# A change to a kernel

A Trainium2 kernel in raw Bass. Each change is traced through the code before it is run; then its result is given, and at the end why.

## The inputs

From the reference program:

~~~python
kernel_name = 'mk_flamingo_gated_d2_seqx_r4_ec4d10'
~~~

The reference program's inputs, by name, type and shape:

~~~text
x: float32 [4, 1024, 256]
ctx_1024: float32 [4, 77, 256]
mask_BxSxS2_bk0: bool [4, 1024, 77]
mask_1x1xSxS2_bk0: bool [1, 1, 1024, 77]
g_xattn: float32 [2]
g_ffn: float32 [2]
L0_xattn_Wq: float32 [256, 256]
L0_xattn_Wk: float32 [256, 256]
L0_xattn_Wv: float32 [256, 256]
L0_ffn_A: float32 [6, 100, 16]
L0_ffn_B: float32 [6, 16, 256]
L0_ffn_w_gate: float32 [256, 6]
L0_ffn_wt_w: float32 [256, 256]
L0_ffn_wt_b: float32 [256]
L0_ffn_wd_w: float32 [256, 256]
L0_ffn_wd_b: float32 [256]
L0_ffn_scale: float32 [1]
L1_xattn_Wv: float32 [16, 16]
L1_xattn_Wk: float32 [16, 16]
L1_xattn_Wq: float32 [16, 16]
L1_xattn_Wo: float32 [256, 256]
L1_xattn_bo: float32 [256]
L1_ffn_g_info: float32 [12, 2, 256]
L1_ffn_W_qkv: float32 [256, 768]
L1_ffn_W_proj: float32 [256, 256]
L1_ffn_b_proj: float32 [256]
~~~

## The kernel

This version passes the check below. Parts that the changes do not touch are left out, as marked.

~~~python
from contextlib import ExitStack
import numpy as np
import concourse.bass as bass
from concourse import mybir
F32 = mybir.dt.float32
BF16 = mybir.dt.bfloat16
U8 = mybir.dt.uint8
ALU = mybir.AluOpType
ACT = mybir.ActivationFunctionType
AX = mybir.AxisListType.X
B, S, C = 4, 1024, 256
KX = 77
# ... lines 13 to 15 left out
P = 128
# ... lines 17 to 20 left out
UNITS = B * 4
# ... lines 22 to 27 left out
def build_program(nc, ins, out):
    ctx = ExitStack()
    with ctx:
# ... lines 31 to 48 left out
        small = sb("small", [P, 544])
# ... lines 50 to 53 left out
        at = [0]
        def w(n):
            at[0] += n
            assert at[0] <= 4608
            return W[:, at[0] - n:at[0]]
# ... lines 59 to 108 left out
        mx0 = small[0:KX, 0:4]
        nb0 = small[0:KX, 4:8]
        den0 = small[0:KX, 8:12]
        rd0 = small[0:KX, 12:16]
        graw = small[:, 16:20]
# ... lines 114 to 130 left out
        gmx = small[:, 32:64]
        eq6 = small[:, 64:256].rearrange("p (i e) -> p i e", e=E)
        gm2 = small[:, 256:288]
        wtie = small[:, 288:294]
        amx = small[:, 296:328].rearrange("p (i o) -> p i o", o=1)
        asum = small[:, 328:360].rearrange("p (i o) -> p i o", o=1)
        arec = small[:, 360:392].rearrange("p (i o) -> p i o", o=1)
        fscale = small[:, 392:393]
# ... lines 139 to 184 left out
        Mn = small[:, 464:496].bitcast(BF16).rearrange("p (u q j) -> p u q j", u=2, q=8)
        rc1 = small[:, 528:544].rearrange("p (q j) -> p q j", q=4)
# ... lines 187 to 261 left out
        mro = XNf[0:16, 1024:1152].bitcast(BF16).rearrange("p (u n) -> p u n", u=2)
# ... lines 263 to 345 left out
        s_turn = sem("turn_filled")
        s_tfree = sem("pair_free")
        s_bfree = sem("small_turn_free")
# ... lines 349 to 366 left out
        def add_tiles(n):
            for a in left[:n]:
                PROLOGUE.append(("tile", a))
                if a == 15:
                    PROLOGUE.append(("rows", 0))
            del left[:n]
        for b in range(B):
# ... lines 374 to 380 left out
            PROLOGUE.append(("register sum", b))
            add_tiles(1)
        add_tiles(2)
        assert not left
        SHIFT = 2
        ORDER = [(n + SHIFT) % 16 for n in range(16)]
        PLAN = [[("tile", n)] for n in range(32)]
        PLAN[2].insert(0, ("rows", 1))
        PLAN[18].insert(0, ("rows", 0))
        PLAN_LAST = [[] for _ in range(32)]
        PLAN_LAST[2].append(("rows", 1))
        PAIRS0 = 33
        TURNS = sum(len(x) for x in PLAN)
        SMALL = [("rows", 1), ("rows", 0)]
        def small_turn(u, what, arg):
            return 2 * u + SMALL.index((what, arg))
        USERS = [("score", n) for n in range(4 * SHIFT)]
        for u in range(UNITS):
            last = u + 1 == UNITS
            for n, s in enumerate(ORDER):
                if s >= SHIFT or not last:
                    v = u if s >= SHIFT else u + 1
                    USERS += [("score", 64 * v + 4 * s + h) for h in range(4)]
                for what, arg in (PLAN_LAST if last else PLAN)[2 * n] + (PLAN_LAST if last else PLAN)[2 * n + 1]:
                    if what != "tile":
                        USERS.append(("small", small_turn(u, what, arg)))
        PLACE = {x: i for i, x in enumerate(USERS)}
        def third_bank(what, n):
            return bank(4 + PLACE[what, n] % 3)
# ... lines 410 to 416 left out
        def _(sp):
# ... lines 418 to 427 left out
            for i, n in enumerate(("g_xattn", "g_ffn")):
# ... lines 429 to 440 left out
            sp.dma_start(fscale, ins["scale"].rearrange("(a n) -> a n", a=1).to_broadcast([P, 1])).then_inc(s_wf, 16)
# ... lines 442 to 445 left out
            for i, n in enumerate(("wv1T", "wk1T", "wq1")):
# ... lines 447 to 454 left out
            for n, p in enumerate(K_ORDER):
# ... lines 456 to 461 left out
            def load_x_stack(u):
# ... lines 463 to 465 left out
                for n, p in enumerate(Q_ORDER):
# ... lines 467 to 484 left out
            def write_qk(dst, c, filled, written):
                rows = slice(C * (c // 2), C * (c // 2) + C)
                t = slice(512 * (c % 2), 512 * (c % 2) + 512)
                sp.wait_ge(filled, c + 1)
                for a in range(3):
                    sp.dma_start(dst[a, rows, t].rearrange("(j p) n -> p j n", p=P),
# ... lines 491 to 494 left out
            def load_parts(u, j):
                for dst, parts, order in ((QST[j], QP, Q_ORDER), (KST[j], KP, K_ORDER)):
                    for n, a in enumerate(order):
# ... lines 498 to 507 left out
            def load_max_parts(u, j):
                for n, a in enumerate(QM_ORDER):
# ... lines 510 to 514 left out
                for n, a in enumerate(KM_ORDER):
# ... lines 516 to 558 left out
            def store_row(j, half, filled, n, stored):
                sp.wait_ge(filled, n)
                sp.dma_start(MR[half], mro[:, half, :]).then_inc(s_mrw[half], 16)
# ... lines 562 to 570 left out
            def sort_out(u, half):
                b, rows, j = u // 4, 64 * (u % 2), u // 2 % 2
                sp.wait_ge(s_oe2, 2 * u + half + 2)
                for h in range(4):
                    v = slice(rows + 16 * h, rows + 16 * h + 16)
# ... lines 576 to 597 left out
            def body_sp(u, j, last=False, load=True):
                store_row(j, 1, s_bfree, small_turn(u, "rows", 1) + 1, u)
# ... lines 600 to 611 left out
                if not last:
                    store_row(1 - j, 0, s_bfree, small_turn(u, "rows", 0) + 1, u + 1)
# ... lines 614 to 624 left out
            for u in range(UNITS):
                body_sp(u, u % 2, last=u + 1 == UNITS, load=u + 2 < UNITS)
# ... lines 627 to 771 left out
        def _(act):
            act.wait_ge(s_g, 32)
            act.activation(gates[:, :], graw, ACT.Tanh).then_inc(s_gt, 1)
            for n, (dst, i, rows, cols) in enumerate(
# ... lines 776 to 778 left out
                act.copy(dst, bank(i)[0:rows, 0:cols]).then_inc(s_ksc, 1)
# ... lines 780 to 789 left out
            for b in range(B):
                act.wait_ge(s_nb0, 3 * b + 3)
                act.activation(P0[:, b, :], bank(4 + 2 * (b % 2), 2)[0:KX, :], ACT.Exp, bias=nb0[:, b:b + 1],
                               scale=1.0 / 16, accum_out=den0[:, b:b + 1]).then_inc(s_e0, 1)
# ... lines 794 to 824 left out
            for c in range(NC):
                act.wait_ge(s_dl, c + 1)
                act.activation(comb[:, 4 * c:4 * c + 4, :],
                               bank(2 * (c % 2), 2).rearrange("p (i n) -> p i n", i=4), ACT.Exp,
                               scale=fscale).then_inc(s_de, 1)
# ... lines 830 to 868 left out
            for m in range(2 * UNITS):
                if m >= 2:
                    act.wait_ge(s_pv, m - 1)
                for j in range(4):
                    n = 4 * m + j
                    if j == 2 and half_in(m) is not None:
                        part_h(half_in(m), bank(2))
                    act.wait_ge(s_sc, n + 1)
                    act.activation(P1[:, m % 2, j, :], score_bank1(n)[0:KX, :], ACT.Exp,
                                   scale=0.25).then_inc(s_e1, 1)
                if m >= 1:
                    copy_out1(m - 1)
                if m + 2 < 2 * UNITS:
                    stage_rows1(m + 2)
            copy_out1(2 * UNITS - 1)
            for c in range(NC):
                act.wait_ge(s_onT, c + 1)
                if c >= 2:
                    act.wait_ge(s_wo, c - 1)
                act.copy(OnT[:, c % 2], bank(2 * (c % 2), 2).rearrange("p (j t) -> p j t", j=2)).then_inc(s_onc, 1)
            def transpose_copy(c):
                act.wait_ge(s_tr, NC * 4 + c + 1)
                act.copy(XNT3[:, :, 512 * c:512 * c + 512],
                         bank(4, 2).rearrange("p (j t) -> p j t", j=2)).then_inc(s_xt, 1)
            def copy_sums(c):
                act.wait_ge(s_sim, c + 1)
                if c >= 1:
                    act.wait_ge(s_smt, c)
                act.copy(sums, bank(0)).then_inc(s_smc, 1)
            transpose_copy(0)
            for c in range(NC):
                q = q_pair(c).rearrange("p (j t) -> p j t", j=2)
                if c + 1 < NC:
                    transpose_copy(c + 1)
                act.wait_ge(s_qp, c + 1)
                if c >= 2:
                    act.wait_ge(s_qw[c % 2], 48 * (c // 2))
                act.copy(PB2[:, c % 2, 0], q).then_inc(s_qh, 1)
                if c >= 2:
                    act.wait_ge(s_sim, c - 1)
                act.wait_ge(s_qf, c + 1)
                act.activation(Qsq[:, c % 2], Qf[:, c % 2], ACT.Square).then_inc(s_qs, 1)
                if c >= 1:
                    copy_sums(c - 1)
                act.wait_ge(s_qr, c + 1)
                act.copy(PB2[:, c % 2, 1], resQ[:, c % 2]).then_inc(s_qm, 1)
            for c in range(NC):
                act.wait_ge(s_qp, NC + 2 * c + 1)
                if c >= 2:
                    act.wait_ge(s_kw2[c % 2], 48 * (c // 2))
                else:
                    act.wait_ge(s_qw[c % 2], 48 * (NC // 2))
                act.copy(PB2[:, c % 2, 0], k_pair(c).rearrange("p (j t) -> p j t", j=2)).then_inc(s_kh, 1)
                if c == 0:
                    copy_sums(NC - 1)
                act.wait_ge(s_krs, c + 1)
                act.copy(PB2[:, c % 2, 1], resK).then_inc(s_km, 1)
                if c == 1:
                    act.wait_ge(s_smk, 2 * NC)
                    act.activation(rn2, rn2, ACT.Sqrt).then_inc(s_rp, 1)
                    act.preload_act_table_set("natural_log_exp_and_others")
            for b in range(B):
                act.wait_ge(s_rm, 2 * b + 2)
                if b >= 1:
                    act.wait_ge(s_rpt, b)
                act.activation(Pn, bank(4, 2), ACT.Exp, bias=rnm[:, b:b + 1], scale=0.25,
                               accum_out=rden[:, b:b + 1]).then_inc(s_rex, 1)
                act.wait_ge(s_rpt, b + 1)
                if b >= 1:
                    act.wait_ge(s_rv, b)
                act.copy(PnT, bank(6, 2).rearrange("p (k n) -> p k n", k=TB)).then_inc(s_rpc, 1)
            act.wait_ge(s_rv, B)
            def exps(u, s, between=lambda: None):
                act.wait_ge(s_pv2, 16 * u + s + 1)
                for h in range(4):
                    n = 4 * s + h
                    if h == 3:
                        between()
                    act.wait_ge(s_sco, 64 * u + n + 1)
                    act.activation(PR[:, s % 2, h, :], third_bank("score", 64 * u + n), ACT.Exp,
                                   scale=0.25).then_inc(s_sfree, 1)
            def copy_out2(u, half):
                act.wait_ge(s_pv2, 16 * u + 8 * half + 10)
# ... lines 952 to 959 stand in the diff
                    if s >= SHIFT:
                        exps(u, s, between)
                    elif not last:
# ... lines 963 to 968 stand in the diff
            for u in range(UNITS):
                body_act(u, last=u + 1 == UNITS)
        @block.tensor
        def _(pe):
            def keep_warm(i, n):
                for _ in range(n):
                    pe.matmul(bank(i), identB[:, :], identB[:, :].unsqueeze(1).to_broadcast([P, 4, P]),
                              start=True, stop=True)
            pe.wait_ge(s_w0, 64)
            for j in range(2):
                for i in range(2):
                    mm = pe.matmul(bank(4 + j)[:, 0:308], wk0[:, i, P * j:P * j + P], ctxT[:, i, :],
                                   start=(i == 0), stop=(i == 1))
                mm.then_inc(s_ks, 1)
            pe.wait_ge(s_ksc, 2)
            for j in range(2):
                for i in range(2):
                    mm = pe.matmul(bank(6 + j)[:, 0:308], wq0[:, i, P * j:P * j + P], kT0[:, i, :],
                                   start=(i == 0), stop=(i == 1))
                mm.then_inc(s_ks, 1)
            for n in range(2):
                for b in (2 * n, 2 * n + 1):
                    for i in range(2):
                        mm = pe.matmul(bank(4 + n)[0:KX, C * (b % 2):C * (b % 2) + C],
                                       ctxT[:, i, KX * b:KX * b + KX], wv0[:, i, :],
                                       start=(i == 0 and b % 2 == 0), stop=(i == 1), skip_group_check=True)
                mm.then_inc(s_ks, 1)
            def ln_transposes(k, then=lambda c: None):
                pe.wait_ge(s_const, 8)
                for c in range(NC):
                    pe.wait_ge(s_xn, NC * k + c + 1)
                    if NC * k + c >= 2:
                        pe.wait_ge(s_xt, NC * k + c - 1)
                    for j in range(2):
                        for i in range(4):
                            mm = pe.transpose(bank(2 * (c % 2) + j)[:, P * i:P * i + P],
                                              ln_chunk_buf(c)[:, i, P * j:P * j + P], identF[:, :])
                    mm.then_inc(s_tr, 1)
                    then(c)
            def scores0(b):
                pe.wait_ge(s_xt, 2 * b + 2)
                if b < 2:
                    pe.wait_ge(s_ksc, 6)
                else:
                    pe.wait_ge(s_e0, b - 1)
                for q in range(2):
                    for i in range(2):
                        mm = pe.matmul(bank(4 + 2 * (b % 2) + q)[0:KX, :], KW0[:, i, KX * b:KX * b + KX],
                                       XNT[:, i, S * b + 512 * q:S * b + 512 * q + 512],
                                       start=(i == 0), stop=(i == 1))
                mm.then_inc(s_s0, 1)
            ln_transposes(0, lambda c: scores0(c // 2 - 1) if c in (3, 5) else None)
            for b in range(B):
                if 2 <= b + 1 < B:
                    scores0(b + 1)
                if b == 0:
                    pe.wait_ge(s_xt, NC)
                pe.wait_ge(s_v0, b + 1)
                for g in range(4):
                    n = 4 * b + g
                    if n >= 4:
                        pe.wait_ge(s_x1, n - 3)
                    for i in range(2):
                        q = P * (2 * g + i)
                        mm = pe.matmul(bank(g)[:, C * i:C * i + C], P0[:, b, q:q + P], V0s[:, b, :],
                                       start=(i == 0), stop=True, skip_group_check=True)
                    mm.then_inc(s_o0, 1)
            pe.wait_ge(s_wf, 16 * 9)
            pe.wait_ge(s_e0, B)
            for j in range(2):
                for i in range(2):
                    mm = pe.matmul(bank(4 + j)[:, 0:NB16], wtT[:, i, P * j:P * j + P], ballT[:, i, :],
                                   start=(i == 0), stop=(i == 1))
                mm.then_inc(s_ks, 1)
            pe.wait_ge(s_ksc, 8)
            for j in range(2):
                mm = pe.matmul(bank(6)[0:97, 0:C], BWt[:, j, :], wdT[:, j, :], start=(j == 0), stop=(j == 1))
            mm.then_inc(s_ks, 1)
            pe.wait_ge(s_x1, 4 * B)
            pe.wait_ge(s_ksc, 9)
# ... lines 1049 to 1388 left out
            def take_third(what, n):
                place = PLACE[what, n]
                if place >= 3:
                    before, i = USERS[place - 3]
                    pe.wait_ge(s_sfree if before == "score" else s_bfree, i + 1)
                return third_bank(what, n)
            def max_tile(p, a, j):
# ... lines 1396 to 1401 left out
                mm.then_inc(s_turn, 1)
            def max_rows(o, half):
                pe.transpose(o[0:16, 0:P], MX[:, half].rearrange("p j q -> p (j q)"), identF[:, :]).then_inc(s_turn, 1)
# ... lines 1405 to 1422 left out
            def body_pe(u, j, loads, last=False):
                jn = 1 - j
                p = PAIRS0 + 32 * u
                def turns(entries):
                    for what, arg in entries:
                        if what == "tile":
                            max_tile(p + arg, arg, jn)
                        else:
                            o = take_third("small", small_turn(u, what, arg))
                            pe.wait_ge(s_tfree, p + 16 * (1 - arg))
                            max_rows(o, arg)
                if not last:
                    pe.wait_ge(s_mst[jn], 16 * MSTACK_DMAS * loads)
                plan = PLAN_LAST if last else PLAN
                for n, s in enumerate(ORDER):
                    us, js = (u, j) if s >= SHIFT else (u + 1, jn)
                    if s < SHIFT and last:
# ... lines 1440 to 1456 left out
                    if last:
                        project2(n)
                if last:
                    values2(u, 15, j)
            def project2(i):
                c, q = i // 4, i % 4
                n = NC + c
                if i == 0:
                    pe.wait_ge(s_tfree, PAIRS0 + 32 * (UNITS - 1))
# ... lines 1466 to 1481 left out
            for what, arg in PROLOGUE:
                if what == "register scores":
                    register_scores(arg)
                elif what == "register transposes":
                    register_transposes(arg)
                elif what == "register values":
                    register_values(arg)
                elif what == "register sum":
                    register_sum(arg)
                else:
# ... lines 1492 to 1494 left out
                    if what == "tile":
                        max_tile(n, arg, 0)
                    else:
                        o = take_pair(n)
                        pe.wait_ge(s_tfree, n)
                        max_rows(o, arg)
# ... lines 1501 to 1512 left out
            for u in range(UNITS):
                body_pe(u, u % 2, (u + 1) // 2 + 1, last=u + 1 == UNITS)
# ... lines 1515 to 1517 left out
        def _(dve):
            def ln_stats(k, before):
                for b in range(B):
                    before(b)
# ... lines 1522 to 1531 left out
            def ln_chunks(k, chunks, then):
                for c in chunks:
                    dve.wait_ge(s_rs, 2 * (B * k + c // 2) + 2)
                    if NC * k + c >= 2:
                        before = (0, NC, 2 * NC, 4 * NC)[k]
                        dve.wait_ge(s_tr, before + (2 * (c - 1) if k == 2 and c >= 2 else c - 1))
# ... lines 1538 to 1761 left out
            def keep_sums(c):
                dve.wait_ge(s_smt, c + 1)
                for kind, dst in enumerate((rn2, dt2)):
# ... lines 1765 to 1840 left out
            def register_maximum(b):
                dve.wait_ge(s_rq, b + 1)
                dve.tensor_reduce(rmx[:, b:b + 1], bank(4, 2), AX, ALU.max).then_inc(s_rm, 1)
                dve.wait_ge(s_rm, 2 * b + 1)
                dve.tensor_scalar(rnm[:, b:b + 1], rmx[:, b:b + 1], -0.25, None, ALU.mult).then_inc(s_rm, 1)
            for c in range(NC):
                k = k_pair(c).rearrange("p (j t) -> p j t", j=2)
                dve.wait_ge(s_kh, c + 1)
                dve.tensor_copy(KT[:, :, 512 * c:512 * c + 512], k)
                if c >= 1:
                    dve.wait_ge(s_kl, c)
                else:
                    dve.wait_ge(s_sim, NC)
                dve.tensor_tensor(resK, k, PB2[:, c % 2, 0], ALU.subtract).then_inc(s_krs, 1)
                if c == NC - 1:
                    register_maximum(0)
                dve.wait_ge(s_qp, NC + 2 * c + 2)
                if c == 0:
                    dve.wait_ge(s_ql, NC)
                b, t = c // 2, 4 * (c % 2)
                for g in range(4):
                    vv = dve.tensor_copy(V2[:, 4 * b + g, t:t + 4, :],
                                         bank(6, 2).rearrange("p (i n) -> p i n", i=4)[:, :, 64 * g:64 * g + 64])
                vv.then_inc(s_vf, 1)
                class_chain(c)
                if c == 5:
                    register_operands()
            assert ch[0] == CLS_DONE
            def register_masked(b):
                dve.wait_ge(s_rex, b + 1)
                dve.reciprocal(rrd[:, b:b + 1], rden[:, b:b + 1]).then_inc(s_rc2, 1)
                dve.wait_ge(s_rc2, b + 1)
                dve.wait_ge(s_rv, b + 1)
                if b >= 1:
                    dve.wait_ge(s_rsm, b)
                for j in range(2):
                    v = slice(64 * j, 64 * j + 64)
                    dve.scalar_tensor_tensor(omk[v, j].rearrange("p (g d) -> p g d", g=8),
                                             bank(6)[v, 0:P].rearrange("p (g d) -> p g d", g=8), rrd[v, b:b + 1],
                                             rmask[v].unsqueeze(2).to_broadcast([64, 8, D]), ALU.mult,
                                             ALU.mult).then_inc(s_rk, 1)
            def register_kept(b):
                dve.wait_ge(s_rsm, b + 1)
                dve.tensor_scalar(regT[:, :, b, :], bank(7)[:, 0:2 * REG].rearrange("p (j r) -> p j r", j=2), 0.5,
                                  None, ALU.mult).then_inc(s_rgn, 1)
            def turn_wait(n):
                dve.wait_ge(s_turn, n + 1)
            def reduce_tile(n, p, a):
                half, q, h = a // 16, a // 4 % 4, a % 4
                turn_wait(n)
                dve.tensor_reduce(MX[:, half, h, q:q + 1], bank(2 * ((p + 1) % 2), 2), AX, ALU.max).then_inc(s_tfree, 1)
            def rows_turn(n, o, half, free):
                turn_wait(n)
                dve.tensor_scalar(mro[:, half, :], o[0:16, 0:P], -1.0, None, ALU.mult).then_inc(free, 1)
            def invert_sums(k, half):
                dve.wait_ge(s_dd2[half], 48 * k + 16)
                dve.reciprocal(Rd2[:, half, :], Rd2[:, half, :]).then_inc(s_rc2, 1)
            n = 0
            for what, arg in PROLOGUE:
                if what == "register scores":
                    register_maximum(arg)
                elif what == "register values":
                    register_masked(arg)
                elif what == "register sum":
                    register_kept(arg)
                elif what == "tile":
                    reduce_tile(n, n, arg)
                    n += 1
                elif what == "rows":
                    dve.wait_ge(s_rq, B)
                    rows_turn(n, bank(2 * ((n + 1) % 2)), arg, s_tfree)
                    n += 1
            for i in range(LEAD):
                reduce_tile(n + i, n + i, 32 - LEAD + i)
            def body_dve(u, last=False):
                n = PAIRS0 + TURNS * u
                for what, arg in sum(PLAN_LAST if last else PLAN, []):
                    if what == "tile":
                        if arg == 24 and u >= 2 and u % 2 == 0:
                            for half in range(2):
# ... lines 1921 to 1927 stand in the diff
                    o = OT2[:, j, batches, 0:REG]
                    dve.scalar_tensor_tensor(o, o, 0.5, regT[:, j, batches, :], ALU.mult, ALU.add).then_inc(s_avg, 1)
            def x4_chunk(c):
                dve.wait_ge(s_wo, NC + c + 1)
                dve.wait_ge(s_xb, B + c // 2 + 1)
                xs = X[:, 4 * c:4 * c + 4, :]
                dve.scalar_tensor_tensor(xs, bank(2 * (c % 2), 2).rearrange("p (i n) -> p i n", i=4),
                                         gates[:, 3:4], xs, ALU.mult, ALU.add).then_inc(s_x3, 1)
            for u in range(UNITS):
                if u + 1 == UNITS:
                    dve.wait_ge(s_nd2, 4 * (B - 1))
                    average_registers(slice(0, B - 1))
                body_dve(u, last=u + 1 == UNITS)
            x4_chunk(0)
            invert_sums(UNITS // 2 - 1, 0)
            for c in range(1, 3):
                x4_chunk(c)
            dve.wait_ge(s_nd2, UNITS - 1)
            average_registers(slice(B - 1, B))
            for c in range(3, 5):
                x4_chunk(c)
            invert_sums(UNITS // 2 - 1, 1)
            for c in range(5, NC):
                x4_chunk(c)
def kernel(**inputs):
    import numpy as _np
    import concourse.bacc as _bacc
    from concourse import mybir as _mybir
    from concourse.bass_utils import run_bass_kernel_spmd as _run
    i = {k: _np.asarray(v) for k, v in inputs.items()}
    lay = {
        "x": i["x"],
        "ctxT": i["ctx_1024"].transpose(2, 0, 1).reshape(C, B * KX),
        "wk0T": i["L0_xattn_Wk"].T,
        "wq0": i["L0_xattn_Wq"],
        "wv0T": i["L0_xattn_Wv"].T,
        "mask0T": i["mask_BxSxS2_bk0"].transpose(0, 2, 1),
        "mask1T": i["mask_1x1xSxS2_bk0"][0, 0].T,
        "g_xattn": i["g_xattn"],
        "g_ffn": i["g_ffn"],
        "w_gate": i["L0_ffn_w_gate"],
        "ballT": i["L0_ffn_B"].transpose(2, 0, 1).reshape(C, E * R),
        "AT": i["L0_ffn_A"].transpose(0, 2, 1).reshape(E * R, L),
        "A1": i["L0_ffn_A"].transpose(1, 0, 2).reshape(L, E * R),
        "wtT": i["L0_ffn_wt_w"].T,
        "wt_b": i["L0_ffn_wt_b"],
        "wdT": i["L0_ffn_wd_w"].T,
        "wd_b": i["L0_ffn_wd_b"],
        "scale": i["L0_ffn_scale"],
        "wv1T": i["L1_xattn_Wv"].T,
        "wk1T": i["L1_xattn_Wk"].T,
        "wq1": i["L1_xattn_Wq"],
        "wo1T": i["L1_xattn_Wo"].T,
        "bo1": i["L1_xattn_bo"],
        "g_info": i["L1_ffn_g_info"],
        "wqkv": i["L1_ffn_W_qkv"],
        "wproj": i["L1_ffn_W_proj"],
        "bproj": i["L1_ffn_b_proj"],
    }
    nc = _bacc.Bacc("TRN2", target_bir_lowering=False, num_devices=1)
    arrays, args = {}, {}
    for name, a in lay.items():
        a = _np.ascontiguousarray(a)
        arrays[f"in_{name}"] = a
        args[name] = nc.dram_tensor(f"in_{name}", a.shape, _mybir.dt.from_np(a.dtype), kind="ExternalInput").ap()
    out = nc.dram_tensor("out_0", (B, S, C), F32, kind="ExternalOutput").ap()
    build_program(nc, args, out)
    r = _run(nc, [arrays], core_ids=[0])
    return r.results[0]["out_0"]
~~~

## The check

Each version is built for the chip and then run in the instruction-level simulator with its race detector on. The run must end, and the outputs must be finite and agree with the reference within bounds. A version can fail by a data race, a semaphore race, a deadlock, NaN or inf, wrong values, a read of memory that it has not written, or a refusal by the build. The simulator fills memory that was never written with NaN and refuses most reads of bytes that still belong to an earlier tile. The race detector takes semaphore waits and drains, with what follows from them, as order. Queue order serves between TensorE's matmuls and transposes, except in the row-tile case below; on another engine it does not order a compute instruction's write after an earlier compute instruction's read, whatever the distance. It also counts as data races, when nothing orders them, two engines on one PSUM bank and 32-partition quadrant, reads included; two matmuls from different row tiles of one tiling mode into one bank and quadrant; and two Pool instructions in which different Q7 cores both read or both write the same 16 partitions, the cores being counted from each operand's start partition. A wait on an engine's compute instruction covers its earlier compute instructions. Most reads of SBUF or PSUM bytes last written under another tensor's name are refused, padding included.

## Change 1, to the kernel above

~~~diff
--- before.py
+++ after.py
@@ -952,8 +952,13 @@
                 if u >= 1:
                     act.wait_ge(s_od2[half], 80 * u)
                 act.copy(Oe2[:, half, :], bank(7)).then_inc(s_oe2, 1)
+            def copy_rows(u, half, step):
+                before = sum(len(x) for x in (PLAN_LAST if u + 1 == UNITS else PLAN)[:2 * step])
+                act.wait_ge(s_turn, PAIRS0 + TURNS * u + before + 1)
+                act.activation(mro[:, half, :], third_bank("small", small_turn(u, "rows", half))[0:16, 0:P], ACT.Copy,
+                               scale=-1.0).then_inc(s_bfree, 1)
             def body_act(u, last=False):
-                for s in ORDER:
+                for step, s in enumerate(ORDER):
                     def between():
                         if s in (0, 8):
                             copy_out2(u, int(s == 0))
@@ -963,6 +968,9 @@
                         exps(u + 1, s, between)
                     else:
                         between()
+                    for half, at in ((1, 1), (0, 9)):
+                        if step == at and not (last and half == 0):
+                            copy_rows(u, half, step)
             act.sem_inc(s_oe2, 1)
             for s in range(SHIFT):
                 exps(0, s)
@@ -1921,7 +1929,7 @@
                                 invert_sums((u - 2) // 2, half)
                         reduce_tile(n, PAIRS0 + 32 * u + arg, arg)
                     else:
-                        rows_turn(n, third_bank("small", small_turn(u, what, arg)), arg, s_bfree)
+                        assert what == "rows"
                     n += 1
             def average_registers(batches):
                 for j in range(2):
~~~

### Trace

1. Hunks in order.
 - The Activation queue gains `copy_rows(u, half, step)`. It waits on `s_turn`, reads the third bank of a small turn (bank 4, 5 or 6, partitions 0-15, 128 columns), writes `mro[:, half, :]` and raises `s_bfree`.
 - `for s in ORDER` becomes `for step, s in enumerate(ORDER)`.
 - After a step's exps, `copy_rows` runs for half 1 at step 1, and for half 0 at step 9 unless last.
 - In `body_dve` the "rows" entry loses `rows_turn` and becomes an assert; `n += 1` stays.

2. Does the wait name the right turn? `TURNS` is 32 + 2 = 34.
 - Half 1: `PLAN[:2]` holds 2 entries and the row is first in `PLAN[2]`, so its index is 33 + 34u + 2. At u = 0 the wait is for 36, what `turn_wait(35)` asked.
 - Half 0: `PLAN[:18]` holds 18 tiles and one row, 19 entries, so u = 0 waits for 53 and u = 7 for 291.
 - Last, u = 15: `PLAN_LAST[:2]` is empty, so the wait is 33 + 510 + 1 = 544, and the row is the only entry.
 
 All three agree with the TensorE order, which plays `PLAN[2n]` at step n.

3. Does `s_bfree` keep its count? Each unit yields half 1 then half 0, matching `small_turn` 2u and 2u+1. Unit 15 gives only half 1, so the total is 31, and `store_row` asks `small_turn(15, "rows", 1) + 1` = 31. The old DVE increment of `s_bfree` is removed, while the prologue's row uses `s_tfree`. One engine now raises `s_bfree`, so no two producers mix.

4. Can the Activation queue block itself? Around step 1 (s = 3) the users run s3h0, s3h1, s3h2, s3h3, small, s4h0, s4h1, s4h2. `take_third` for the small turn waits on s3h1; s4h2 waits on the small turn.
 
 Activation reaches `copy_rows` after all four exps of s = 3, so s3h1 is already freed. The row's other wait, `s_tfree` at `p + 16 * (1 - arg)`, is met by DVE tiles. DVE no longer handles the row, but still raises `s_tfree` per tile. Step 9 (s = 11) has the same shape.
 
 `between` fires work only at s = 0 and 8, so no `s_od2` wait falls inside these two steps. Compared with before, release is later by the exps h2 and h3, whose scores precede the row in `USERS`. Lines 1440 to 1456 are left out; the printed place order gives no cycle.

5. Could SP stall from the later `s_bfree`? The row itself was already gated on s3h1 or s11h1, and the new release comes at the end of that same step. No new wait on SP is added between them, so this closes.

6. Are the PSUM accesses ordered? The matmul-side producer is `pe.transpose(...).then_inc(s_turn, 1)`, and the increment sits on the transpose itself, which the Trainium skill's PSUM page requires. The next writer of that bank waits `s_bfree` through `take_third`. The earlier reader was an exp, covered by `s_sfree`. DVE no longer reads the bank at all.

7. Does DVE lose an order it needed? `MX[:, 1]` is next written by tile 16, whose `turn_wait` counts past the row (n kept by `n += 1`), and TensorE finishes in program order. `MX[:, 0]` is rewritten by tile 0 of the next unit, later still. In unit 15 DVE now does no turn; `x4_chunk` waits on `s_wo` anyway.

8. Is the write of `mro` safe against older accesses? The first half-0 row is written by DVE in the prologue. TensorE waits `s_tfree` 33 + 32u or more before each `max_rows`, so the Activation wait on `s_turn` inherits all DVE work up to there, including the earlier tenants DVE touched in `XNf`.
 
 The DMA read by `store_row` must also be over. Lines 562 to 570 are left out, so the use of `s_mrw` there is unseen; any order that reached DVE through `s_turn` or its own earlier waits reaches Activation through the same `s_turn`.

9. Is the instruction legal and equal in value? ACTIVATE computes func(scale * in + bias), so Copy with scale -1.0 negates. The Trainium skill's ScalarE page puts copy in every table set, so no wrong table results. Source is fp32 PSUM, output bf16 SBUF, both starting at partition 0, 16 by 128. The loop variable `at` is local to `body_act`, so `w` keeps its list.

10. Forecast: no fault was found. The riskiest access is Activation's rewrite of `mro` while an earlier row store may still read it. `act.wait_ge(s_turn, PAIRS0 + TURNS * u + before + 1)` closes it as far as printed, since it carries the same turn DVE used. The version is expected to pass.

Verdict before the run: it passes the check (chance of passing: 87 in 100).

### Result

The version passed the check. It also gave the right result on a Trainium2 chip.

## Why change 1 passed

A near version deadlocked:

~~~text
DeadlockException: Deadlock detected!
simulate(): machine quiescent with 42 timeline(s) still parked — deadlock:
  core 0 I-1362: parked on SemWait { wait: SyncWait { sync_type: semaphore, id: 241, ant_name: Some("small_turn_free"), wait_mode: sem_ge_imm, wait_value: Some(31), wait_reg: None }, receive_overhead_ns: 0 }
  core 0 I-16395: parked on SemWait { wait: SyncWait { sync_type: semaphore, id: 241, ant_name: Some("small_turn_free"), wait_mode: sem_ge_imm, wait_value: Some(31), wait_reg: None }, receive_overhead_ns: 29 }
[cut]
~~~

From that version to this one:

~~~diff
--- before.py
+++ after.py
@@ -954,5 +954,5 @@
                 act.copy(Oe2[:, half, :], bank(7)).then_inc(s_oe2, 1)
             def copy_rows(u, half, step):
-                before = sum(len(x) for x in PLAN[:2 * step])
+                before = sum(len(x) for x in (PLAN_LAST if u + 1 == UNITS else PLAN)[:2 * step])
                 act.wait_ge(s_turn, PAIRS0 + TURNS * u + before + 1)
                 act.activation(mro[:, half, :], third_bank("small", small_turn(u, "rows", half))[0:16, 0:P], ACT.Copy,
~~~

The change could most easily have broken in the last unit, where the row's position among the turns differs. `copy_rows` must wait for exactly the transpose that fills its bank. For u = 15 the line `(PLAN_LAST if u + 1 == UNITS else PLAN)[:2 * step]` takes two empty lists, so `before` is 0 and the wait is 33 + 34·15 + 0 + 1 = 544. That is the last increment of `s_turn`, since `PLAN_LAST` holds one entry.

The near version counted `PLAN[:2 * step]`, two tiles that unit 15 never plays, and so waited for 546. No TensorE instruction raises the count beyond 544, so the copy never ran and `s_bfree` stopped at 30.

Both printed parks wait for "small_turn_free" to reach 31. One is likely `store_row`, with `small_turn(15, "rows", 1) + 1` = 31. The other is likely `take_third` for the score three places after that row. The message does not name their engines. The deciding rule comes from the code: a wait must not exceed the increments that its producer will make.

The trace in hindsight. The forecast was right. Step 2 decided it, with 544 in unit 15; steps 3 and 4 recount correctly too.

On step 8: the unit 15 row waits for `s_tfree` at 33 + 480 = 513, raised before `dve.wait_ge(s_nd2, 4 * (B - 1))`, so that count alone does not carry that wait; `s_avg`, for which TensorE waits in `project2` before the row's transpose, does.

Step 6 says "DVE no longer reads the bank at all"; in the prologue `register_maximum` still reads `bank(4, 2)`. Only the small-turn read is gone.

Step 4 rested partly on left-out lines, and step 8 did on the `s_mrw` use. The run settles both for the simulator; on the chip the run only gave the right result.

To carry over. When a consumer moves to another engine and its wait value is computed from a schedule list, recount the value from the list the producer plays, above all in a last iteration with its own shorter list, and compare it with the producer's final count.
